# A change to a kernel

A Trainium2 kernel in Tile for eight cores. Each change is traced through the code before it is run; then its result is given, and at the end why.

## The inputs

From the reference program:

~~~python
kernel_name = 'mk_seq_postln_d1_jaxref_r8_b71119'
~~~

The reference program's inputs, by name, type and shape, before any split over the cores:

~~~text
L0_attn_x: bfloat16 [4, 512, 128]
L0_attn_Wq: bfloat16 [128, 128]
L0_attn_Wk: bfloat16 [128, 128]
L0_attn_Wv: bfloat16 [128, 128]
L0_attn_Wg: bfloat16 [128, 128]
L0_attn_Wgk1: bfloat16 [128, 16]
L0_attn_Wgk2: bfloat16 [16, 128]
L0_attn_bgk2: bfloat16 [128]
L0_attn_gamma: bfloat16 [128]
L0_attn_beta: bfloat16 [128]
L0_attn_Wout: bfloat16 [128, 128]
L0_ffn_w1_w: bfloat16 [512, 128]
L0_ffn_w1_s: bfloat16 [512]
L0_ffn_w2_w: bfloat16 [512, 128]
L0_ffn_w2_s: bfloat16 [512]
L0_ffn_h1_w: bfloat16 [512, 512]
L0_ffn_h1_s: bfloat16 [512]
L0_ffn_h2_w: bfloat16 [512, 512]
L0_ffn_h2_s: bfloat16 [512]
L0_ffn_w3_w: bfloat16 [128, 512]
L0_ffn_w3_s: bfloat16 [128]
~~~

## The kernel

This version passes the check below.

~~~python
import ml_dtypes
import numpy as np
import concourse.bass as bass
from concourse import masks, mybir
from concourse.libnrt import CoreAddress, get_dma_mask_from_physical
from concourse.replica_groups import logical_to_physical_core_id
BF = mybir.dt.bfloat16
F32 = mybir.dt.float32
ACTF = mybir.ActivationFunctionType
ALU = mybir.AluOpType
GROUP = [list(range(8))]
def input_shard_spec():
    four = ("core_a", "core_b")
    spec = {"L0_attn_x": (four, None, None)}
    for w in ("w1", "w2"):
        spec["L0_ffn_%s_w" % w] = (four, None)
        spec["L0_ffn_%s_s" % w] = (four,)
    for w in ("h1", "h2"):
        spec["L0_ffn_%s_w" % w] = (four, "hbm")
        spec["L0_ffn_%s_s" % w] = (four,)
    spec["L0_ffn_w3_w"] = (None, four)
    return spec
def _constants():
    p = np.arange(128)
    head = p // 8
    eye = np.eye(128, dtype=np.float32)
    same = (head[:, None] == head[None, :]).astype(np.float32)
    later = (p[:, None] > p[None, :]).astype(np.float32)
    cols = dict(later=later, later_eye=later + eye, same=same, center=eye - 1.0 / 128)
    offsets, parts, at = {}, [], 0
    for name, a in cols.items():
        offsets[name] = (at, at + a.shape[1])
        at += a.shape[1]
        parts.append(a)
    table = np.concatenate(parts, axis=1).astype(ml_dtypes.bfloat16)
    masks = np.concatenate([np.zeros_like(same), same], axis=0).astype(ml_dtypes.bfloat16)
    return offsets, table, masks
def kernel(tc, ins, outs):
    nc = tc.nc
    out = outs[0][:]
    I = {k.replace("L0_", ""): v[:] for k, v in ins.items()}
    offsets, table_np, masks_np = _constants()
    first = float(ml_dtypes.bfloat16(0.996 * (128e-5) ** 0.5))
    second = float(ml_dtypes.bfloat16((128e-5 - first ** 2) ** 0.5))
    eps_parts = (first / 128, second / 128)
    table_d = nc.inline_tensor(table_np, name="const_table")
    masks_d = nc.inline_tensor(masks_np, name="const_masks")
    from contextlib import ExitStack
    ENG = mybir.EngineType
    with ExitStack() as ctx:
        sb = ctx.enter_context(tc.sbuf_pool(name="sb", bufs=1))
        ps = ctx.enter_context(tc.psum_pool(name="ps", bufs=1))
        def T(shape, dt=BF, name=None):
            return sb.tile(shape, dt, name=name)
        def bank(n, shape, dt=F32, name=None):
            return ps.tile(shape, dt, name=name, tag="bank%d" % n, bufs=1)
        pe, act, dve, pool, sp_ = nc.tensor, nc.scalar, nc.vector, nc.gpsimd, nc.sync
        WCOLS = 7 * 128
        W1, W2, H1, H2, W3 = 0, 128, 256, 512, 768
        every1 = T([128, 8, 256], name="every1")
        every2 = T([128, 8, 640], name="every2")
        rest = [T([128, 4, 256], BF, name="rest%d" % h) for h in range(2)]
        sched = ctx.enter_context(ExitStack())
        sched.enter_context(tc.manual_schedule(engines={ENG.PE, ENG.DVE, ENG.Activation, ENG.Pool, ENG.SP}))
        pe_half = pe.snap(pe.partition_id() % 2)
        xt = T([128, 2, 2, 128], name="xt")
        tab = T([128, table_np.shape[1]], name="tab")
        mask = T([128, 128], name="mask")
        wgk1 = T([128, 128], name="wgk1")
        wgk2 = T([128, 128], name="wgk2")
        bmat = T([128, 128], name="bmat")
        wk, wq, wv, wg, wo = (T([128, 128], name=n) for n in ("wk", "wq", "wv", "wg", "wo"))
        wsh = T([128, WCOLS], name="wsh")
        srow = T([128, WCOLS], name="srow")
        gbt = T([128, 2], name="gbt")
        s3c = T([128, 1], name="s3c")
        zero = T([128, 512], BF, name="zero")
        dve.memset(wgk2[:], 0.0)
        dve.memset(wgk1[:], 0.0)
        dve.memset(zero[:], 0.0)
        dve.memset(bmat[:], 0.0)
        eye_t = T([128, 128], name="eye_t")
        pool.dma_start(out=wgk2[0:16, :], in_=I["attn_Wgk2"])
        pool.dma_start(out=bmat[0:1, :], in_=I["attn_bgk2"].unsqueeze(0))
        masks.make_identity(nc, eye_t[:])
        eye = eye_t[:]
        def row(src, at, times):
            r = src.unsqueeze(0).unsqueeze(1).to_broadcast((128, times, 128))
            return dict(out=srow[:, at:at + times * 128].rearrange("p (t c) -> p t c", t=times), in_=r)
        act.preload_act_table_set("natural_log_exp_and_others")
        act.dma_start(out=wgk1[:, 0:16], in_=I["attn_Wgk1"])
        sp_.dma_start(out=xt[:], in_=I["attn_x"][0].rearrange("(h p b) j -> p h b j", h=2, p=128, b=2))
        sp_.dma_start(out=wk[:], in_=I["attn_Wk"])
        sp_.dma_start(out=wv[:], in_=I["attn_Wv"])
        pool.dma_start(out=wq[:], in_=I["attn_Wq"])
        sp_.dma_start(out=wsh[:, H1:H1 + 256], in_=I["ffn_h1_w"])
        sp_.dma_start(out=wsh[:, H2:H2 + 256], in_=I["ffn_h2_w"])
        act.dma_start(**row(I["ffn_h1_s"], H1, 2))
        act.dma_start(**row(I["ffn_h2_s"], H2, 2))
        sp_.dma_start(out=s3c[:], in_=I["ffn_w3_s"].unsqueeze(1))
        sp_.dma_start(out=wsh[:, W1:W1 + 128], in_=I["ffn_w1_w"])
        sp_.dma_start(out=wsh[:, W2:W2 + 128], in_=I["ffn_w2_w"])
        sp_.dma_start(**row(I["ffn_w1_s"], W1, 1))
        sp_.dma_start(**row(I["ffn_w2_s"], W2, 1))
        sp_.dma_start(out=wsh[:, W3:W3 + 128], in_=I["ffn_w3_w"])
        sp_.dma_start(out=tab[:], in_=table_d[:, :])
        sp_.dma_start(out=wg[:], in_=I["attn_Wg"])
        sp_.dma_start(out=gbt[:, 0:1], in_=I["attn_gamma"].unsqueeze(1))
        sp_.dma_start(out=gbt[:, 1:2], in_=I["attn_beta"].unsqueeze(1))
        sp_.dma_start(out=wo[:], in_=I["attn_Wout"])
        def const(name):
            a, b = offsets[name]
            return tab[:, a:b]
        nones = T([128, 256], name="nones")
        meanc = T([128, 1], name="meanc")
        eps = T([128, 1], F32, name="eps")
        xo = T([128, 260], name="xo")
        xp_ = T([128, 256], name="xp_")
        gate = T([128, 257], F32, name="gate")
        cum = T([128, 257], F32, name="cum")
        dve.memset(nones[:], -1.0)
        dve.memset(meanc[:], 1.0 / 128)
        dve.memset(eps[:], 1e-5)
        limit = T([128, 1], F32, name="limit")
        dve.memset(limit[:], 85.0)
        nhalf = T([128, 2], F32, name="nhalf")
        epsc = T([128, 2], name="epsc")
        for n in range(2):
            dve.memset(epsc[:, n:n + 1], eps_parts[n])
        dve.memset(nhalf[:], -0.5)
        dve.memset(xo[:, 256:260], 0.0)
        dve.memset(gate[:, 256:257], 0.0)
        dve.memset(cum[:, 0:1], 1.0)
        for h in range(2):
            dve.memset(rest[h][:], 0.0)
        warm = bank(7, [128, 512], F32, "warm")
        def heat(n, cols=512):
            for _ in range(n):
                pe.matmul(warm[:, 0:cols], zero[:, 0:128], zero[:, 0:cols], start=True, stop=True)
        heat(1)
        heat(1, 256)
        H = [slice(0, 128), slice(128, 256)]
        xo_ps = bank(4, [128, 256], BF, "xo_ps")
        for b in range(2):
            src = xt[:, bass.ds(pe_half, 1), 1 - b, :].rearrange("p o j -> p (o j)")
            pe.transpose(xo_ps[:, H[b]], src, eye)
        w1T_ps = bank(5, [128, 128], BF, "w1T_ps")
        pe.transpose(w1T_ps[:], wgk1[:], eye)
        xp_ps = bank(6, [128, 256], BF, "xp_ps")
        for b in range(2):
            pe.transpose(xp_ps[:, H[b]], xt[:, 0, 1 - b, :], eye)
        heat(1, 256)
        dve.tensor_copy(xo[:, 0:256], xo_ps[:])
        wgk1T = T([128, 128], name="wgk1T")
        act.mul(wgk1T[:], w1T_ps[:], -1.0)
        act.copy(xp_[:], xp_ps[:])
        own = xo[:, 0:256]
        own_e = xo[:, 128:256]
        own_o = xo[:, 0:128]
        own_shift = xo[:, 0:258].rearrange("p (s c) -> p s c", s=2)[:, :, 0:128]
        prev = [xp_[:, h] for h in H]
        wrepk = T([128, 8, 128], name="wrepk")
        wrepq = T([128, 8, 128], name="wrepq")
        for w, wr in ((wk, wrepk), (wq, wrepq)):
            pool.tensor_copy(
                wr[:].rearrange("i k (h v) -> i k h v", v=8),
                w[:].rearrange("i (h k) -> i k h", k=8).unsqueeze(3).to_broadcast((128, 8, 16, 8)),
            )
        send = ctx.enter_context(ExitStack())
        cc = send.enter_context(tc.collective(replica_groups=GROUP, shared_outs=[every1[:], every2[:]], sems=2))
        pid = sp_.partition_id()
        sp_.dma_start(out=mask[:], in_=masks_d[bass.ds((pid % 2) * 128, 128), :])
        w12_ps = bank(5, [128, 128], F32, "w12_ps")
        pe.matmul(w12_ps[:], wgk1T[:], wgk2[:], start=True, stop=True)
        w12 = T([128, 128], name="w12")
        dve.tensor_copy(w12[:], w12_ps[:])
        w12r = T([128, 128], name="w12r")
        dve.tensor_tensor(w12r[:], w12_ps[:], w12[:], ALU.subtract)
        y_ps = bank(3, [128, 256], F32, "y_ps")
        pe.matmul(y_ps[:], bmat[:], nones[:], start=True, stop=False)
        v_ps = bank(4, [128, 256], F32, "v_ps")
        pe.matmul(v_ps[:], wv[:], own, start=True, stop=True)
        pe.matmul(y_ps[:], w12[:], own, start=False, stop=False)
        pe.matmul(y_ps[:], w12r[:], own, start=False, stop=True)
        vv = T([128, 2, 128], name="vv")
        act.copy(vv[:].rearrange("p b t -> p (b t)"), v_ps[:])
        krO, krE = [], []
        def krep(lst, at, cols, name):
            t = bank(at, [128, 4, 128], F32, name)
            g = len(lst)
            for n in range(4):
                pe.matmul(t[:, n, :], wrepk[:, 4 * g + n, :], cols, start=True, stop=True)
            lst.append(t)
        kv_o = T([128, 8, 128], name="kv_o")
        kv_e = T([128, 8, 128], name="kv_e")
        vge = T([128, 128], name="vge")
        def kvmul(dst, src, g, v):
            dve.tensor_tensor(dst[:, 4 * g:4 * g + 4], src[g][:], v.unsqueeze(1).to_broadcast((128, 4, 128)), ALU.mult)
        krep(krO, 0, own_o, "krO")
        yp_ps = bank(5, [128, 2, 128], F32, "yp_ps")
        for b in range(2):
            pe.matmul(yp_ps[:, b, :], nones[:, 0:128], bmat[:], start=True, stop=False)
            pe.matmul(yp_ps[:, b, :], prev[b], w12[:], start=False, stop=False)
            pe.matmul(yp_ps[:, b, :], prev[b], w12r[:], start=False, stop=True)
        ypf = yp_ps[:].rearrange("p b c -> p (b c)")
        krep(krO, 1, own_o, "krO")
        krep(krE, 2, own_e, "krE")
        a_own = T([128, 256], F32, name="a_own")
        e_own = T([128, 256], F32, name="e_own")
        l_own = T([128, 256], F32, name="l_own")
        sp = T([128, 256], F32, name="sp")
        for h in H:
            act.activation(a_own[:, h], y_ps[:, h], ACTF.Abs)
        for h in H:
            act.activation(e_own[:, h], a_own[:, h], ACTF.Exp, scale=-1.0)
        for h in H:
            act.activation(l_own[:, h], e_own[:, h], ACTF.Ln, bias=1.0)
        kvmul(kv_o, krO, 0, vv[:, 0, :])
        for h in H:
            dve.scalar_tensor_tensor(sp[:, h], y_ps[:, h], 0.0, l_own[:, h], ALU.max, ALU.add)
        a_prev = T([128, 256], F32, name="a_prev")
        e_prev = T([128, 256], F32, name="e_prev")
        l_prev = T([128, 256], BF, name="l_prev")
        r_prev = T([128, 256], BF, name="r_prev")
        act.activation(a_prev[:], ypf, ACTF.Abs)
        act.activation(gate[:, H[0]], sp[:, H[0]], ACTF.Exp, scale=-1.0 / 16)
        act.activation(gate[:, H[1]], sp[:, H[1]], ACTF.Exp, scale=-1.0 / 16)
        kvmul(kv_o, krO, 1, vv[:, 0, :])
        pair = T([128, 128], F32, name="pair")
        s3f = T([128, 1], F32, name="s3f")
        s3_eye = T([128, 128], name="s3_eye")
        s3_mean = T([128, 128], name="s3_mean")
        pool.tensor_copy(s3f[:], s3c[:])
        pool.tensor_scalar(s3_eye[:], eye, s3f[:], None, ALU.mult)
        pool.tensor_tensor(vge[:], vv[:, 1, :], gate[:, 0:128], ALU.mult)
        pool.tensor_tensor(pair[:], gate[:, 0:128], gate[:, 128:256], ALU.mult)
        qr = T([128, 8, 2, 128], name="qr")
        qp = {}
        def qrep(g):
            qp[g] = bank(g % 2, [128, 2, 2, 128], F32, "qp")
            for n in range(2):
                pe.matmul(qp[g][:, n], wrepq[:, 2 * g + n, :], own_shift, start=True, stop=True)
        def qcopy(g):
            act.copy(qr[:, 2 * g:2 * g + 2].rearrange("p k b t -> p (k b t)"), qp[g][:].rearrange("p k b t -> p (k b t)"))
        def qgate(g):
            pool.tensor_tensor(
                qr[:, 2 * g:2 * g + 2, 1, :], qr[:, 2 * g:2 * g + 2, 1, :],
                gate[:, 129:257].unsqueeze(1).to_broadcast((128, 2, 128)), ALU.mult,
            )
        wog = T([128, 128], name="wog")
        wob = T([128, 128], name="wob")
        gbf = T([128, 2], F32, name="gbf")
        mine1 = T([128, 256], name="mine1")
        mine2 = T([128, 640], name="mine2")
        qrep(0)
        wt1_ps = bank(4, [128, 256], BF, "wt1_ps")
        for n in range(2):
            pe.transpose(wt1_ps[:, n * 128:(n + 1) * 128], wsh[:, n * 128:(n + 1) * 128], eye)
        krep(krE, 3, own_e, "krE")
        qrep(1)
        u_ps = []
        def ustart(g):
            u_ps.append(bank((6, 2)[g], [128, 4, 128], F32, "u_ps"))
            pe.matmul(u_ps[g][:], eye, kv_o[:, 4 * g:4 * g + 4], start=True, stop=False)
        def uend(g):
            pe.matmul(u_ps[g][:], eye, kv_e[:, 4 * g:4 * g + 4], start=False, stop=True)
        ustart(0)
        dve.tensor_tensor(mine1[:], wt1_ps[:], srow[:, 0:256], ALU.mult)
        wt_ps = bank(4, [128, 512], BF, "wt_ps")
        for n in range(2, 6):
            pe.transpose(wt_ps[:, (n - 2) * 128:(n - 1) * 128], wsh[:, n * 128:(n + 1) * 128], eye)
        qcopy(0)
        act.activation(e_prev[:], a_prev[:], ACTF.Exp, scale=-1.0)
        act.activation(r_prev[:], ypf, ACTF.Relu)
        act.activation(l_prev[:], e_prev[:], ACTF.Ln, bias=1.0)
        qcopy(1)
        qgate(0)
        pool.tensor_scalar(s3_mean[:], nones[:, 0:128], s3f[:], 1.0 / 128, ALU.mult, ALU.mult)
        pool.tensor_copy(gbf[:], gbt[:])
        qgate(1)
        kvmul(kv_e, krE, 0, vge[:])
        kvmul(kv_e, krE, 1, vge[:])
        uend(0)
        kvp_ps = bank(7, [128, 2, 2, 128], F32, "kvp_ps")
        for b in range(2):
            pe.matmul(kvp_ps[:, 0, b, :], prev[b], wk[:], start=True, stop=True)
            pe.matmul(kvp_ps[:, 1, b, :], prev[b], wv[:], start=True, stop=True)
        dl_ps = bank(5, [128, 2, 128], F32, "dl_ps")
        for b, first in ((0, "later"), (1, "later_eye")):
            for n, part in enumerate((r_prev, l_prev)):
                pe.matmul(dl_ps[:, b, :], const(first), part[:, 0:128], start=n == 0, stop=False)
                pe.matmul(dl_ps[:, b, :], const("later"), part[:, 128:256], start=False, stop=n == 1)
        qrep(2)
        q_ps = bank(3, [128, 3, 128], F32, "q_ps")
        pe.matmul(q_ps[:, 0:2, :], wq[:], own, start=True, stop=True)
        pe.matmul(q_ps[:, 2, :], wk[:], own_e, start=True, stop=True)
        e_g = T([128, 256], F32, name="e_g")
        r_g = T([128, 256], F32, name="r_g")
        l_g = T([128, 256], F32, name="l_g")
        sig = T([128, 256], F32, name="sig")
        sg = T([128, 256], BF, name="sg")
        woT = T([128, 128], name="woT")
        ra = T([128, 384], name="ra")
        kvsb = T([128, 2, 2, 128], name="kvsb")
        act.copy(kvsb[:], kvp_ps[:])
        decay = T([128, 2, 128], F32, name="decay")
        act.activation(decay[:], dl_ps[:], ACTF.Exp, scale=-1.0 / 16)
        qcopy(2)
        qq = T([128, 3, 128], name="qq")
        act.copy(qq[:], q_ps[:])
        vhat = T([128, 2, 128], name="vhat")
        pool.tensor_tensor(vhat[:], kvsb[:, 1], decay[:], ALU.mult)
        qgate(2)
        S = T([128, 8, 128], name="S")
        prod = T([128, 8, 2, 128], name="prod")
        def scan(k):
            dve.tensor_tensor_scan(S[:, k, :], pair[:], u_ps[k // 4][:, k % 4, :], 0.0, ALU.mult, ALU.add)
        def prods(k, n):
            dve.tensor_tensor(
                prod[:, k:k + n], S[:, k:k + n].unsqueeze(2).to_broadcast((128, n, 2, 128)), qr[:, k:k + n], ALU.mult,
            )
        def sums(k, n, at=(0, 1)):
            for b in at:
                for kk in range(k, k + n):
                    pe.matmul(o_at[b], const("center"), prod[:, kk, b], start=b == 0 and kk == 0, stop=False)
        for k in range(4):
            scan(k)
        ustart(1)
        uend(1)
        g_ps = bank(6, [128, 256], F32, "g_ps")
        pe.matmul(g_ps[:], wg[:], own, start=True, stop=True)
        w3_ps = bank(5, [128, 128], F32, "w3_ps")
        pe.matmul(w3_ps[:], wsh[:, W3:W3 + 128], s3_eye[:], start=True, stop=False)
        pe.matmul(w3_ps[:], wsh[:, W3:W3 + 128], s3_mean[:], start=False, stop=True)
        qrep(3)
        dve.tensor_tensor_scan(cum[:, 1:129], pair[:], zero[:, 0:128], 1.0, ALU.mult, ALU.add)
        prods(0, 4)
        qk = T([128, 128], name="qk")
        pool.tensor_tensor(qk[:], qq[:, 2, :], qq[:, 1, :], ALU.mult)
        pool.tensor_tensor(cum[:, 129:257], gate[:, 128:256], cum[:, 0:128], ALU.mult)
        act.activation(r_g[:], g_ps[:], ACTF.Relu, bias=limit[:])
        woT_ps = bank(7, [128, 128], BF, "woT_ps")
        pe.transpose(woT_ps[:], wo[:], eye)
        qcopy(3)
        act.copy(woT[:], woT_ps[:])
        act.activation(e_g[:], r_g[:], ACTF.Exp, bias=limit[:], scale=-1.0)
        inc1 = cc.remote_dma_broadcast_einops(every1[:], mine1[:], remote_sem=cc.sems[0], repeat="R p f -> S p R f")
        st_bd = T([128, 128], BF, name="st_bd")
        st_ps = bank(0, [128, 128], F32, "st_ps")
        for b in range(2):
            pe.matmul(st_ps[:], kvsb[:, 0, b, :], vhat[:, b, :], start=b == 0, stop=b == 1)
        scan(4)
        dve.tensor_tensor(st_bd[:], st_ps[:], mask[:], ALU.mult)
        ra_ps = bank(3, [128, 384], F32, "ra_ps")
        pe.matmul(ra_ps[:, 0:256], st_bd[:], qq[:, 0:2, :].rearrange("p b t -> p (b t)"), start=True, stop=True)
        pe.matmul(ra_ps[:, 256:384], const("same"), qk[:], start=True, stop=True)
        o_ps = [bank(n, [128, 132], F32, "o_ps") for n in (7, 1)]
        o_at = [o_ps[0][:, 0:128], o_ps[1][:, 1:129]]
        woc_ps = bank(0, [128, 128], F32, "woc_ps")
        pe.matmul(woc_ps[:], woT[:], const("center"), start=True, stop=True)
        sums(0, 4, (0,))
        pe.matmul(o_ps[1][:], eye, zero[:, 0:132], start=True, stop=False)
        sums(0, 4, (1,))
        act.copy(ra[:], ra_ps[:])
        act.activation(l_g[:], e_g[:], ACTF.Ln, bias=1.0)
        act.copy(mine2[:, 512:640], w3_ps[:])
        act.activation(sig[:], l_g[:], ACTF.Exp, scale=-1.0)
        act.activation(wob[:], woc_ps[:], ACTF.Copy, scale=gbf[:, 1:2])
        act.activation(wog[:], woc_ps[:], ACTF.Copy, scale=gbf[:, 0:1])
        qgate(3)
        cr = T([128, 256], name="cr")
        pool.tensor_tensor(cr[:], ra[:, 0:256], cum[:, 1:257], ALU.mult)
        dv = T([128, 128], name="dv")
        scan(5)
        scan(6)
        prods(4, 2)
        sums(4, 2)
        scan(7)
        dve.tensor_tensor(dv[:], ra[:, 256:384], vv[:, 1, :], ALU.mult)
        prods(6, 1)
        prods(7, 1)
        dve.tensor_tensor(sg[:], g_ps[:], sig[:], ALU.mult)
        dve.tensor_tensor(mine2[:, 0:512], wt_ps[:], srow[:, 256:768], ALU.mult)
        inc2 = cc.remote_dma_broadcast_einops(every2[:], mine2[:], remote_sem=cc.sems[1], repeat="R p f -> S p R f")
        pe.matmul(o_ps[1][:, 0:128], const("center"), dv[:], start=False, stop=False)
        xc_ps = [bank(n, [128, 128], F32, "xc_ps") for n in (3, 2)]
        sums(6, 1)
        for b in range(2):
            pe.matmul(o_ps[b][:, 0:128], const("center"), cr[:, H[b]], start=False, stop=False)
            pe.matmul(o_at[b], const("center"), prod[:, 7, b], start=False, stop=True)
        pe.matmul(xc_ps[0][:], xo[:, H[0]], const("center"), start=True, stop=False)
        pe.matmul(xc_ps[1][:], xo[:, H[1]], const("center"), start=True, stop=False)
        xres = [T([128, 128], F32, name="xres%d" % b) for b in range(2)]
        sq = T([128, 256], BF, name="sq")
        for b in range(2):
            act.activation(sq[:, H[b]], o_ps[b][:, 0:128], ACTF.Square)
        cc.wait_inc(cc.sems[0], inc1, acquire=[every1[:]])
        cc.wait_inc(cc.sems[1], inc2, acquire=[every2[:]])
        send.close()
        var_ps = [bank(n, [128, 2], F32, "var_ps") for n in (6, 4)]
        a_ps = [bank(n, [128, 128], F32, "a_ps") for n in (0, 5)]
        for b in range(2):
            pe.matmul(xc_ps[b][:], sg[:, H[b]], wob[:], start=False, stop=True)
        m = T([128, 256], BF, name="m")
        for b in range(2):
            dve.tensor_tensor(m[:, H[b]], o_ps[b][:, 0:128], sg[:, H[b]], ALU.mult)
        for b in range(2):
            pe.matmul(var_ps[b][:, 0:1], sq[:, H[b]], meanc[:], start=True, stop=True)
        for b in range(2):
            pe.matmul(a_ps[b][:], m[:, H[b]], wog[:], start=True, stop=True)
        lnv = [T([128, 1], F32, name="lnv%d" % b) for b in range(2)]
        rstd = [T([128, 1], F32, name="rstd%d" % b) for b in range(2)]
        act.copy(xres[0][:], xc_ps[0][:])
        act.activation(lnv[0][:], var_ps[0][:, 0:1], ACTF.Ln, bias=eps[:])
        act.activation(lnv[1][:], var_ps[1][:, 0:1], ACTF.Ln, bias=eps[:])
        act.activation(rstd[0][:], lnv[0][:], ACTF.Exp, scale=-0.5)
        act.activation(rstd[1][:], lnv[1][:], ACTF.Exp, scale=-0.5)
        dve.tensor_copy(xres[1][:], xc_ps[1][:])
        xp = T([128, 2, 128], BF, name="xp")
        xsq = T([128, 2, 128], F32, name="xsq")
        ss1 = T([128, 2], F32, name="ss1")
        ln1 = T([128, 2], F32, name="ln1")
        rs1 = T([128, 2], F32, name="rs1")
        for b in range(2):
            dve.scalar_tensor_tensor(xp[:, b, :], a_ps[b][:], rstd[b][:], xres[b][:], ALU.mult, ALU.add)
        for b in range(2):
            act.activation(xsq[:, b, :], xp[:, b, :], ACTF.Square, scale=128.0 ** -0.5, accum_out=ss1[:, b:b + 1])
        act.activation(ln1[:], ss1[:], ACTF.Ln, bias=eps[:])
        act.activation(rs1[:], ln1[:], ACTF.Exp, scale=-0.5)
        act.preload_act_table_set("silu_and_others")
        x1 = T([128, 2, 128], BF, name="x1")
        x1T_ps = [bank(n, [128, 128], BF, "x1T_ps") for n in (7, 4)]
        x1T = T([128, 256], BF, name="x1T")
        junk = bank(6, [128, 512], F32, "junk")
        def keep_warm(n, cols=512):
            for _ in range(n):
                pe.matmul(junk[:, 0:cols], zero[:, 0:128], zero[:, 0:cols], start=True, stop=True)
        keep_warm(5)
        keep_warm(1, 128)
        for b in range(2):
            dve.tensor_scalar(x1[:, b, :], xp[:, b, :], rs1[:, b:b + 1], None, ALU.mult)
            pe.transpose(x1T_ps[b][:].rearrange("j (h p) -> j h p", h=2), x1[:, b, :], eye.rearrange("j (p h) -> j h p", h=2))
        for b in range(2):
            dve.tensor_copy(
                x1T[:].rearrange("j (h b p) -> j h b p", h=2, b=2)[:, :, 1 - b], x1T_ps[b][:].rearrange("j (h p) -> j h p", h=2),
            )
        def wslot(rank, at):
            if at < 256:
                return every1[:, rank, at:at + 128]
            return every2[:, rank, at - 256:at - 128]
        hid = [[T([128, 4, 128], name="hid%d%d" % (n, b)) for b in range(2)] for n in range(3)]
        th = T([128, 2, 4, 128], name="th")
        at1 = [[(0, 2), (3, 4)], [(5, 7), (1, 6)]]
        for b in range(2):
            for q in range(2):
                p1 = bank(at1[b][q][0], [128, 2, 128], F32, "p1")
                p2 = bank(at1[b][q][1], [128, 2, 128], F32, "p2")
                for w, p, at in ((0, p1, W1), (1, p2, W2)):
                    for n in range(2):
                        pe.matmul(p[:, n, :], wslot(2 * (2 * q + n) + w, at), x1T[:, H[b]], start=True, stop=True)
                for n in ((0, 1), (1, 2)) if b == q == 0 else ((0, 2),):
                    at = slice(2 * q + n[0], 2 * q + n[1])
                    act.activation(th[:, b, at, :], p1[:, n[0]:n[1]], ACTF.Silu)
                    dve.tensor_tensor(hid[0][b][:, at, :], th[:, b, at, :], p2[:, n[0]:n[1]], ALU.mult)
        act.preload_act_table_set("gelu_and_others")
        at2 = {(1, 0): (0, 2), (1, 1): (5, 7), (2, 0): (1, 6), (2, 1): (0,)}
        def part(n, b, at, dst, ob, ibs):
            for ib in ibs:
                pe.matmul(dst, wslot(2 * ob + ib // 2, at + 128 * (ib % 2)), hid[n - 1][b][:, ib, :], start=ib == 0, stop=ib == 3)
        def layer(n, b, at, qs):
            for q in qs:
                acc = bank(at2[n, b][q], [128, 2, 128], F32, "acc%d%d" % (n, b))
                for o in range(2):
                    part(n, b, at, acc[:, o, :], 2 * q + o, range(4))
                act.activation(hid[n][b][:, 2 * q:2 * q + 2, :], acc[:], ACTF.Gelu)
        acc = [bank(n, [128, 2, 128], F32, "acc10") for n in at2[1, 0]]
        part(1, 0, H1, acc[0][:, 0, :], 0, range(2))
        part(1, 0, H1, acc[1][:, 0, :], 2, range(2))
        y3 = [bank(n, [128, 130], F32, "y3") for n in (3, 4)]
        def out_start(b):
            pe.matmul(y3[b][:, 128:130], nones[:, 0:128], epsc[:], start=True, stop=True)
            pe.matmul(y3[b][:, 0:128], x1T[:, H[b]], eye, start=True, stop=False)
        out_start(0)
        part(1, 0, H1, acc[0][:, 0, :], 0, range(2, 4))
        part(1, 0, H1, acc[0][:, 1, :], 1, range(4))
        act.activation(hid[1][0][:, 0:2, :], acc[0][:], ACTF.Gelu)
        part(1, 0, H1, acc[1][:, 0, :], 2, range(2, 4))
        part(1, 0, H1, acc[1][:, 1, :], 3, range(4))
        act.activation(hid[1][0][:, 2:4, :], acc[1][:], ACTF.Gelu)
        layer(1, 1, H1, (0, 1))
        layer(2, 0, H2, (0, 1))
        layer(2, 1, H2, (0,))
        cc = send.enter_context(tc.collective(replica_groups=GROUP, shared_outs=[r[:] for r in rest], sems=2))
        ysq = [T([128, 130], F32, name="ysq%d" % b) for b in range(2)]
        yc = [T([128, 128], BF, name="yc%d" % b) for b in range(2)]
        ss2 = [T([128, 1], F32, name="ss2%d" % b) for b in range(2)]
        rs2 = [T([128, 1], F32, name="rs2%d" % b) for b in range(2)]
        fin = [T([128, 128], BF, name="fin%d" % h) for h in range(2)]
        def out_part(b, ibs):
            for ib in ibs:
                pe.matmul(y3[b][:, 0:128], hid[2][b][:, ib, :], wslot(2 * ib, W3), start=False, stop=ib == 3)
        def out_square(b):
            act.activation(ysq[b][:], y3[b][:], ACTF.Square, scale=128.0 ** -0.5, accum_out=ss2[b][:])
            dve.tensor_copy(yc[b][:], y3[b][:, 0:128])
        def out_rstd(b):
            pool.tensor_tensor(rs2[b][:], ss2[b][:], nhalf[:, 0:1], ALU.pow)
        def out_scale(b):
            dve.tensor_scalar(fin[b][:], yc[b][:], rs2[b][:], None, ALU.mult)
        rows = out.rearrange("a (p h b) j -> p a h (b j)", h=2, b=2)
        def to_first():
            for arm in tc.SwitchCoreId(engines=[ENG.Pool, ENG.DVE], n=128):
                rank = arm.logical % 8
                base = arm.logical - rank
                phys = [logical_to_physical_core_id(base + r, 0) for r in range(8)]
                dst = CoreAddress.from_physical(phys[0])
                mask_of = [get_dma_mask_from_physical(c, phys[0]) for c in phys]
                def send_half(h):
                    for b in range(2):
                        cc.remote_dma(
                            rest[h][64 * (rank % 2):64 * (rank % 2) + 64, rank // 2, b * 128:b * 128 + 128], fin[h][64 * b:64 * b + 64, :],
                            remote_sem=cc.sems[h], pid=dst.pnc, routing_id=dst.rid, dma_engine_mask=mask_of[rank],
                        )
                send_half(0)
                out_rstd(1)
                out_scale(1)
                send_half(1)
                if not rank:
                    total = 2 * sum(bin(mk).count("1") for mk in mask_of)
                    for h in range(2):
                        cc.wait_inc(cc.sems[h], total, acquire=[rest[h][:]])
        out_part(0, range(4))
        tail = [bank(n, [128, 128], F32, "tail") for n in (2, 5)]
        for o in range(2):
            part(2, 1, H2, tail[o][:], 2 + o, range(4))
        out_start(1)
        out_square(0)
        out_rstd(0)
        out_scale(0)
        act.activation(hid[2][1][:, 2, :], tail[0][:], ACTF.Gelu)
        act.activation(hid[2][1][:, 3, :], tail[1][:], ACTF.Gelu)
        out_part(1, range(4))
        out_square(1)
        to_first()
        send.close()
        for h in range(2):
            nc.sync.dma_start(out=rows[:, :, h, :], in_=rest[h][:])
        sched.close()
~~~

## The check

Each version is built for the chip and then run in the instruction-level simulator with its race detector on. The run must end, and the outputs must be finite and agree with the reference within bounds. A version can fail by a data race, a semaphore race, a deadlock, NaN or inf, wrong values, a read of memory that it has not written, or a refusal by the build. The simulator fills memory that was never written with NaN and refuses most reads of bytes that still belong to an earlier tile. Tile gives a tile its slot at its first write; tiles of one tag take their slots in the order in which the code first writes them, while other ready work may be reordered; a deadlock over slots is found when the kernel is built. The race detector takes semaphore waits and drains, with what follows from them, as order. Queue order serves between TensorE's matmuls and transposes, except in the row-tile case below; on another engine it does not order a compute instruction's write after an earlier compute instruction's read, whatever the distance. It also counts as data races, when nothing orders them, two engines on one PSUM bank and 32-partition quadrant, reads included; two matmuls from different row tiles of one tiling mode into one bank and quadrant; and two Pool instructions in which different Q7 cores both read or both write the same 16 partitions, the cores being counted from each operand's start partition. A wait on an engine's compute instruction covers its earlier compute instructions. Most reads of SBUF or PSUM bytes last written under another tensor's name are refused, padding included.

## Change 1, to the kernel above

~~~diff
--- before.py
+++ after.py
@@ -123,11 +123,9 @@
         dve.memset(eps[:], 1e-5)
         limit = T([128, 1], F32, name="limit")
         dve.memset(limit[:], 85.0)
-        nhalf = T([128, 2], F32, name="nhalf")
         epsc = T([128, 2], name="epsc")
         for n in range(2):
             dve.memset(epsc[:, n:n + 1], eps_parts[n])
-        dve.memset(nhalf[:], -0.5)
         dve.memset(xo[:, 256:260], 0.0)
         dve.memset(gate[:, 256:257], 0.0)
         dve.memset(cum[:, 0:1], 1.0)
@@ -503,7 +501,7 @@
             act.activation(ysq[b][:], y3[b][:], ACTF.Square, scale=128.0 ** -0.5, accum_out=ss2[b][:])
             dve.tensor_copy(yc[b][:], y3[b][:, 0:128])
         def out_rstd(b):
-            pool.tensor_tensor(rs2[b][:], ss2[b][:], nhalf[:, 0:1], ALU.pow)
+            pool.tensor_scalar(rs2[b][:], ss2[b][:], -0.5, None, ALU.pow)
         def out_scale(b):
             dve.tensor_scalar(fin[b][:], yc[b][:], rs2[b][:], None, ALU.mult)
         rows = out.rearrange("a (p h b) j -> p a h (b j)", h=2, b=2)
~~~

### Trace

1. The diff, hunk by hunk.
 - Hunk 1 removes the tile `nhalf`, `[128, 2]` F32 in pool `sb`, and its only writer `dve.memset(nhalf[:], -0.5)`. `epsc` and its two memsets stay.
 - Hunk 2 changes `out_rstd(b)`: the Pool `tensor_tensor` with inputs `ss2[b][:]` and `nhalf[:, 0:1]` becomes a Pool `tensor_scalar` with input `ss2[b][:]`, immediate -0.5, no second scalar, and op `ALU.pow`. Output `rs2[b]`, `[128, 1]` F32 in SBUF, is unchanged. No PSUM bank, semaphore or pool tag of the bank kind is touched.

2. Remaining users of `nhalf`. The name occurs in three places of the kernel: the `T(...)` call, the memset, and the operand in `out_rstd`. All three go. No undefined name is left at trace time, and no read of unwritten bytes can come from it.

3. Space. Each tile has its own name in `sb`, bufs=1, so removal of one only frees bytes. Later tiles may shift by one padded unit, which changes no relation between live tiles. No growth, no total needed.

4. The operand form of the new instruction. Is `tensor_scalar(out, in, imm, None, op)` accepted on Pool? The kernel has `pool.tensor_scalar(s3_eye[:], eye, s3f[:], None, ALU.mult)` with the same positional shape, and `pool.tensor_scalar(s3_mean[:], nones[:, 0:128], s3f[:], 1.0 / 128, ALU.mult, ALU.mult)`, which has a float in the second scalar slot. So Pool takes this instruction, a pointer first scalar with `None`, and immediates. A float in the first slot with `None` second is the simpler member of the same form. `ALU.pow` was already run on Pool through `tensor_tensor`; whether a builder table admits pow for one form and not the other on Pool, the Trainium skill does not say. The residual risk lies here, and no printed line shows a refusal.

5. Operand order: does pow compute `ss2 ** -0.5` and not `(-0.5) ** ss2`? Before, in0 = `ss2`, in1 = -0.5, giving in0 ** in1. In the scalar form the tensor is the left operand and the scalar the right. A use elsewhere, `scalar_tensor_tensor(sp, y_ps, 0.0, l_own, ALU.max, ALU.add)`, does not decide order, since max and add commute. The conventional order gives `ss2 ** -0.5`.

6. Value and precision. `ss2[b]` is the accumulator of `Square` with `scale=128.0 ** -0.5` over 130 columns of `y3[b]`: 128 data columns plus two that hold ∓(first, second), built from `nones` times `epsc`. With eps_parts = first/128 and second/128, the contraction over 128 rows gives -first and -second; their squares sum to about 128e-5, and divided by 128 give 1e-5. So `ss2` > 0 and the power is finite. The immediate -0.5 is fp32-exact, as was the memset value. Rows: all 128 partitions of `ss2` are written by the activation. The result is the same number as before.

7. Order. Writer of `ss2[b]` is Activation (`out_square`); reader is Pool; the reader of `rs2[b]` is DVE in `out_scale`. Tile generates these waits from the operands, and the operands `ss2` and `rs2` still appear. For b=0: `out_square(0)`, `out_rstd(0)`, `out_scale(0)` before the switch. For b=1: `out_square(1)` precedes `to_first()`, and within every arm `out_rstd(1)` then `out_scale(1)` follow `send_half(0)`, with engines `[ENG.Pool, ENG.DVE]`.

8. Did the removed input carry a wait something else needed? The dependency was Pool on an early DVE memset. Pool reads much later DVE or DVE-ordered data, for instance `cum` in `cr` (scan on DVE after the memset), and DVE's memset of `rest` precedes those too. Thus is the ordering of `rest[h]` memset against incoming remote writes affected? The removed memset stood before `dve.memset(rest[h][:], 0.0)`, so a wait on it never covered `rest`. The collective carries `shared_outs=[r[:] for r in rest]`, unaltered.

9. Core conflicts on Pool: `rs2`, `ss2` start at partition 0 and span 128, so core k serves 16k..16k+15 on both sides. One SBUF input and fp32 operands; the DVE/Pool shared port only costs time. No PSUM operand.

10. Arms of the switch: the new instruction sits once per arm with an immediate, so no register or pointer has to be set up per arm.

11. Weighing. Nothing in data, order or memory changes. The riskiest access is the new `pow` immediate on Pool; `pool.tensor_scalar(..., 1.0 / 128, ALU.mult, ALU.mult)` shows the form with an immediate, and the earlier Pool pow shows the op. A refusal at build remains the only live alternative. The forecast is a pass.

Verdict before the run: it passes the check (chance of passing: 88 in 100).

### Result

The version was refused by the build.

~~~text
AssertionError: tensor_scalar on nc.gpsimd: op0=pow and op1=bypass must each be one of bypass, add, subtract, mult, max, min, is_equal, is_gt, is_ge, is_le, is_lt, the Pool engine's TENSOR_SCALAR op set (neuron-cc: NCC_IXCG966 "Instruction engine check failed (Pool)"; a bit-vector op pair is a Vector-engine-only form there, NCC_IBIR766). not_equal and the bit-vector ops run on nc.vector.tensor_scalar; divide, pow, mod and abs_max on neither engine's tensor_scalar
~~~

## Why change 1 failed

Another version passed the same check. Against the failing version:

~~~diff
--- before.py
+++ after.py
@@ -123,9 +123,11 @@
         dve.memset(eps[:], 1e-5)
         limit = T([128, 1], F32, name="limit")
         dve.memset(limit[:], 85.0)
+        nhalf = T([128, 2], F32, name="nhalf")
         epsc = T([128, 2], name="epsc")
         for n in range(2):
             dve.memset(epsc[:, n:n + 1], eps_parts[n])
+        dve.memset(nhalf[:], -0.5)
         dve.memset(xo[:, 256:260], 0.0)
         dve.memset(gate[:, 256:257], 0.0)
         dve.memset(cum[:, 0:1], 1.0)
@@ -490,7 +492,7 @@
         layer(2, 1, H2, (0,))
         cc = send.enter_context(tc.collective(replica_groups=GROUP, shared_outs=[r[:] for r in rest], sems=2))
         ysq = [T([128, 130], F32, name="ysq%d" % b) for b in range(2)]
-        yc = [T([128, 128], BF, name="yc%d" % b) for b in range(2)]
+        yc = [T([128, 128], F32, name="yc%d" % b) for b in range(2)]
         ss2 = [T([128, 1], F32, name="ss2%d" % b) for b in range(2)]
         rs2 = [T([128, 1], F32, name="rs2%d" % b) for b in range(2)]
         fin = [T([128, 128], BF, name="fin%d" % h) for h in range(2)]
@@ -501,7 +503,7 @@
             act.activation(ysq[b][:], y3[b][:], ACTF.Square, scale=128.0 ** -0.5, accum_out=ss2[b][:])
             dve.tensor_copy(yc[b][:], y3[b][:, 0:128])
         def out_rstd(b):
-            pool.tensor_scalar(rs2[b][:], ss2[b][:], -0.5, None, ALU.pow)
+            pool.tensor_tensor(rs2[b][:], ss2[b][:], nhalf[:, 0:1], ALU.pow)
         def out_scale(b):
             dve.tensor_scalar(fin[b][:], yc[b][:], rs2[b][:], None, ALU.mult)
         rows = out.rearrange("a (p h b) j -> p a h (b j)", h=2, b=2)
~~~

The deciding line is `pool.tensor_scalar(rs2[b][:], ss2[b][:], -0.5, None, ALU.pow)`. With `None` as the second scalar and no second op given, the builder sees op0=pow and op1=bypass. Its message lists what the Pool engine's TENSOR_SCALAR takes: bypass, add, subtract, mult, max, min and the comparisons is_equal, is_gt, is_ge, is_le, is_lt. `pow` is outside that set, so the assertion fires while the kernel is being built, likely at the first traced call, `out_rstd(0)`. The message adds that pow runs on neither engine's `tensor_scalar`, so a move to the Vector engine would not have been accepted either. The rule comes from the message.

The last hunk of the repair restores `pool.tensor_tensor(rs2[b][:], ss2[b][:], nhalf[:, 0:1], ALU.pow)`, a form the build accepts on Pool with pow. The first hunk restores the tile `nhalf` and `dve.memset(nhalf[:], -0.5)`, which that operand needs. Together they remove the refused instruction rather than quiet the check. The other hunk of the repair, which makes `yc` F32, has no part in the refusal.

On a chip. The build refuses this version, so no program exists and nothing reaches a chip.

The trace in hindsight. Step 4 went wrong. It asked the right question, then let the form and the op be proved separately: "Pool takes this instruction", and "`ALU.pow` was already run on Pool through `tensor_tensor`". Legality belongs to the pair of instruction and op. The two printed `pool.tensor_scalar` calls use only `ALU.mult`, and pow appears only in `tensor_tensor`, so no printed line shows pow in a `tensor_scalar` on any engine. A further printed hint is that the passing kernel keeps a tile and a memset merely to hold a constant -0.5, though an immediate would be shorter.

Step 11 repeats the error as its closing argument. Step 5 is harmless but idle, since operand order had no part in the refusal.

Step 6 counts correctly: the columns hold -first and -second, and (first² + second²)/128 is about 1e-5. Its "∓" should be a plain minus sign. Steps 2, 3 and 7 to 10 name no fault and do not bear on the refusal.

To carry over. When a change moves an ALU op from `tensor_tensor` to `tensor_scalar` on Pool, check that this op is allowed in that instruction on that engine; a call of the same form with `mult` and a `pow` in another instruction do not show it.
